# A change to a kernel

A Trainium2 kernel in raw Bass. Each change is traced through the code before it is run; then its result is given, and at the end why.

## The inputs

From the reference program:

~~~python
kernel_name = 'mk_rec_standalone_d1_rec_r8_e1a572'
~~~

The reference program's inputs, by name, type and shape:

~~~text
r_last_memory: float32 [2048, 64]
r_all_memory: float32 [2048, 50, 64]
r_seq_item: int32 [2048, 50]
L0_rec_Wr: float32 [64, 64]
L0_rec_Ur: float32 [64, 64]
L0_rec_Vr_w: float32 [64]
L0_rec_Vr_b: float32 []
~~~

## The kernel

This version passes the check below. Lines that stand in the diff are not repeated here, as marked.

~~~python
from contextlib import ExitStack
import concourse.bass as bass
from concourse import mybir
F32 = mybir.dt.float32
BF16 = mybir.dt.bfloat16
I32 = mybir.dt.int32
ALU = mybir.AluOpType
ACT = mybir.ActivationFunctionType
AX = mybir.AxisListType
BATCH, SEQ, HID, ITEMS = 2048, 50, 64, 5000
P = 128
PAIR = 2 * SEQ
# ... lines 13 to 19 stand in the diff
ROWS = 2 * MAJORS
# ... lines 21 to 29 stand in the diff
KINDS = 5
X_PIECES = ((0, 4), (4, 8), (8, GROUPS))
STORES = 3
def chunks_of(g):
    return range(4 * g, min(4 * g + 4, CHUNKS))
def kind_of(g):
    return g % 2 if g < 6 else 2 if g == 6 else 3 + (g - 7) % 2
def group_at(j, slot, lag):
    at = slot - lag
    if -HEAD <= at < GROUPS - HEAD:
        s, g = j + 1, at + HEAD
    elif at >= HEAD_SLOT:
        s, g = j + 2, at - HEAD_SLOT
    else:
        return None
# ... lines 45 to 50 stand in the diff
    return number(s, g) - (1 if g else 0)
def wait(eng, sem, value):
    if not isinstance(value, int) or value > 0:
        eng.wait_ge(sem, value)
def steps(eng, last, body, first=0):
    for j in range(first):
        body(j)
    with eng.Fori(first, last) as j:
        body(j)
    for j in range(last, SUPERS):
        body(j)
def build(nc, last_memory, all_memory, seq_item, Wr, Ur, Vr_w, Vr_b, out):
    x_dram = all_memory.rearrange("(t p r) s h -> t p (r s h)", p=P, r=2)
    last_dram = last_memory.rearrange("(t p r) h -> p t (r h)", p=P, r=2)
    item_dram = seq_item.rearrange("(t p r) s -> p t (r s)", p=P, r=2)
    out_rows = out.rearrange("(t i g r) n -> t i r g n", i=SLOTS, g=BATCH_PAIRS, r=2)
    with ExitStack() as ctx:
        def sb(name, shape, dt=F32):
            return ctx.enter_context(nc.sbuf_tensor(name, shape, dt))
        def bank(name):
            return ctx.enter_context(nc.psum_tensor(name, [P, 512], F32))
        def sem(name):
            return ctx.enter_context(nc.semaphore(name))
        ident = sb("ident", [P, P])
        w_nat = sb("w_nat", [HID, 2, P])
        w_t = sb("w_t", [P, 2, HID])
        v_col = sb("v_col", [P, 1])
        v_w = sb("v_w", [P, 4, 32])
        vb_col = sb("vb_col", [P, 1])
        iota_a = sb("iota_a", [P, ROWS], BF16)
# ... lines 81 to 87 stand in the diff
        it_code = sb("it_code", [P, SUPERS, PAIR])
        it_minor = sb("it_minor", [P, SUPERS, PAIR])
        codes_t = sb("codes_t", [PAIR, SUPERS, 2, P], BF16)
        x = sb("x", [P, PAIR * HID])
        xt = sb("xt", [P, KINDS, 2, 512])
        h = sb("h", [P, 2, 512])
        s_sb = sb("s_sb", [P, 512])
        sc = sb("sc", [P, PAIR])
        sc_max = sb("sc_max", [P, 2])
        sc_sub = sb("sc_sub", [P, PAIR])
        e = sb("e", [P, PAIR])
        e_sum = sb("e_sum", [P, 2])
        e_inv = sb("e_inv", [P, 2])
        prob = sb("prob", [P, PAIR])
        prob_t = sb("prob_t", [PAIR, P])
        rest1 = sb("rest1", [PAIR, P])
        rest2 = sb("rest2", [PAIR, P])
        ones = sb("ones", [PAIR, P])
# ... lines 106 to 137 stand in the diff
        h_ready = sem("h_ready")
        h_used = sem("h_used")
        s_ready = sem("s_ready")
        st_full = sem("st_full")
        softmax_step = sem("softmax_step")
        e_ready = sem("e_ready")
        pt_full = sem("pt_full")
# ... lines 145 to 150 stand in the diff
        out_ready = sem("out_ready")
        stored = [sem(f"stored{i}") for i in range(STAGES)]
        block = ctx.enter_context(nc.Block())
        @block.sync
        def _(sp):
            def load_x(s, piece):
                g0, g1 = X_PIECES[piece]
                lo, hi = 4 * g0 * P, min(4 * g1, CHUNKS) * P
                sp.dma_start(x[:, lo:hi], x_dram[s, :, lo:hi]).then_inc(x_loaded[piece], 16)
            def reload_x(s, piece):
                if isinstance(s, int) and s >= SUPERS:
                    return
                sp.wait_ge(xt_full, number(s - 1, X_PIECES[piece][1]))
                load_x(s, piece)
            def fill_last(s, row):
                for half in range(2):
# ... lines 167 to 173 stand in the diff
                        copy(1, 0, 4, 0, fill_0)
                        copy(2, 0, 1, 0, fill_0)
                        copy(2, 1, 4, 1, fill_0)
                    else:
                        copy(3, 0, 4, 1, fill_1)
                        copy(4, 0, 4, 1, fill_1)
            def refill_last(s, row):
                if isinstance(s, int) and s >= SUPERS:
                    return
                sp.wait_ge(a_full, number(s - 1, GROUPS if row else 7))
                fill_last(s, row)
            def body(j, scatter=True):
                for slot in range(SLOTS):
                    if slot == 4:
                        reload_x(j + 2, 2)
                    if slot == 5:
# ... lines 190 to 196 stand in the diff
                              .then_inc(stored[buf], 16)
                        sp.dma_start(out_rows[j, slot, :, :, WHOLE * RUN:ITEMS],
                                     stage[buf][WHOLE:ROWS:MAJORS, :, 0:TAIL]).then_inc(stored[buf], 16)
                    if slot == HEAD_SLOT + 4:
                        reload_x(j + 3, 0)
# ... lines 202 to 223 stand in the diff
            body(-1, scatter=False)
            steps(sp, SUPERS - 3, body)
            for buf in range(STAGES):
                sp.wait_ge(stored[buf], 16 * STORES * SUPERS * (SLOTS // STAGES))
        @block.gpsimd
        def _(pool):
            pool.memset(v_w[:, :, :], 0.0).then_inc(zeroed, 1)
            pool.memset(ident[:, :], 0.0).then_inc(consts, 1)
            pool.wait_ge(consts, 1)
            pool.affine_select(out=ident[:, :], in_=ident[:, :], compare_op=ALU.not_equal, fill=1.0, base=0,
                               pattern=[[-1, P]], channel_multiplier=1).then_inc(consts, 1)
            pool.memset(ones[:, :], 1.0)
            pool.iota(iota_a[:, :], pattern=[[1, ROWS]], base=0, channel_multiplier=0,
                      allow_small_or_imprecise_dtypes=True)
            pool.iota(iota_b[:, :], pattern=[[1, RUN]], base=0, channel_multiplier=0,
                      allow_small_or_imprecise_dtypes=True).then_inc(consts, 1)
            def body(j):
                s = j + 1
# ... lines 242 to 248 stand in the diff
                pool.wait_ge(part_step, 5 * s + 2)
                pool.tensor_tensor(parts[:, 1, :], rest1[:, :], ones[:, :], ALU.mult).then_inc(part_step, 1)
                pool.wait_ge(part_step, 5 * s + 3)
                pool.tensor_tensor(rest2[:, :], rest1[:, :], parts[:, 1, :], ALU.subtract).then_inc(part_step, 1)
                pool.wait_ge(part_step, 5 * s + 4)
                pool.tensor_tensor(parts[:, 2, :], rest2[:, :], ones[:, :], ALU.mult).then_inc(part_step, 1)
            pool.wait_ge(consts, 3)
            body(-1)
            steps(pool, SUPERS - 1, body)
        @block.scalar
# ... lines 259 to 279 stand in the diff
                        act.activation(s_sb[:, :], s_ps[:, :], ACT.Identity, bias=vb_col[:, 0:1]).then_inc(s_ready, 1)
                    if chain and slot == 10:
                        act.wait_ge(softmax_step, 6 * s + 3)
                        act.activation(e[:, :], sc_sub[:, :], ACT.Exp).then_inc(e_ready, 1)
                    if chain and slot == 12:
                        act.wait_ge(pt_full, s + 1)
                        wait(act, part_step, 5 * s)
                        act.activation(prob_t[:, :], misc_ps[0:PAIR, 0:P], ACT.Copy).then_inc(pt_ready, 1)
                    if (at := group_at(j, slot, 2)) is not None:
                        g, n = at[1], len(chunks_of(at[1])) * P
                        act.wait_ge(a_full, number(*at) + 1)
# ... lines 291 to 343 stand in the diff
                for t in range(4):
                    for_j = 4 if t < 3 else 1
                    for_c = 4 if t < 3 else 2
                    src = misc_ps[:, :].rearrange("p (c j m) -> p j c m", c=4, j=4)
                    dst = sc[:, 32 * t:32 * t + 8 * for_j if t < 3 else PAIR]
                    ins = dve.tensor_copy(dst.rearrange("p (j c m) -> p j c m", j=for_j, c=for_c),
                                          src[:, 0:for_j, 0:for_c, 2 * t:2 * t + 2])
                ins.then_inc(softmax_step, 1)
                by_row = lambda ap: ap[:, :].rearrange("p (r s) -> p r s", r=2)
                dve.wait_ge(softmax_step, 6 * s + 1)
                dve.tensor_reduce(sc_max[:, :], by_row(sc), AX.X, ALU.max).then_inc(softmax_step, 1)
                dve.wait_ge(softmax_step, 6 * s + 2)
                dve.tensor_tensor(by_row(sc_sub), by_row(sc), sc_max[:, :].unsqueeze(2).to_broadcast((P, 2, SEQ)),
                                  ALU.subtract).then_inc(softmax_step, 1)
            def softmax_tail(s):
                by_row = lambda ap: ap[:, :].rearrange("p (r s) -> p r s", r=2)
                dve.wait_ge(e_ready, s + 1)
                dve.tensor_reduce(e_sum[:, :], by_row(e), AX.X, ALU.add).then_inc(softmax_step, 1)
                dve.wait_ge(softmax_step, 6 * s + 4)
                dve.reciprocal(e_inv[:, :], e_sum[:, :]).then_inc(softmax_step, 1)
                dve.wait_ge(softmax_step, 6 * s + 5)
# ... lines 365 to 417 stand in the diff
                for half in range(2):
# ... lines 419 to 427 stand in the diff
        def _(pe):
            def transpose(dst, src):
                return pe.transpose(dst, src, ident[0:src.shape[0], 0:src.shape[0]])
            def body(j, scatter=True, slots=range(SLOTS)):
# ... lines 432 to 437 stand in the diff
                        if g == 0:
                            wait(pe, s_ready, at[0])
                        strip = slice(32 * (g % 4), 32 * (g % 4) + 32)
                        pe.matmul(s_ps[strip, 0:n], v_w[:, g // 4, :], h[:, g % 2, 0:n], start=g < 4,
                                  stop=g + 4 >= GROUPS, skip_group_check=True).then_inc(h_used, 1)
                    if (at := group_at(j, slot, 0)) is not None:
                        g = at[1]
# ... lines 445 to 457 stand in the diff
                            pe.wait_ge(fill_1, 16 * 4 * (at[0] + 1))
                        wait(pe, h_ready, freed(*at))
                        for half in range(2):
                            ins = pe.matmul(a_ps[g % 2][HID * half:HID * (half + 1), 0:n], w_t[:, half, :],
# ... lines 462 to 477 stand in the diff
                        wait(pe, pt_ready, s)
                        for c in range(4):
                            ins = transpose(misc_ps[:, c * P:(c + 1) * P], s_sb[:, c * P:(c + 1) * P])
                        ins.then_inc(st_full, 1)
                    if chain and slot == 11:
                        pe.wait_ge(softmax_step, 6 * s + 6)
                        transpose(misc_ps[0:PAIR, 0:P], prob[:, :]).then_inc(pt_full, 1)
            pe.wait_ge(consts, 2)
            pe.wait_ge(w_loaded, 4 * 16)
            for k in range(2):
# ... lines 488 to 509 stand in the diff
def kernel(**inputs):
    import numpy as np
    import concourse.bacc as bacc
    from concourse.bass_utils import run_bass_kernel_spmd
    nc = bacc.Bacc("TRN2", target_bir_lowering=False, num_devices=1)
    names = ["r_last_memory", "r_all_memory", "r_seq_item", "L0_rec_Wr", "L0_rec_Ur", "L0_rec_Vr_w", "L0_rec_Vr_b"]
    arrays, args = {}, []
    for name in names:
        a = np.ascontiguousarray(inputs[name])
        if a.ndim == 0:
            a = a.reshape(1)
        arrays[name] = a
        args.append(nc.dram_tensor(name, a.shape, mybir.dt.from_np(a.dtype), kind="ExternalInput").ap())
    out = nc.dram_tensor("out", (BATCH, ITEMS), F32, kind="ExternalOutput").ap()
    build(nc, *args, out)
    r = run_bass_kernel_spmd(nc, [arrays], core_ids=[0])
    return r.results[0]["out"]
~~~

## The check

Each version is built for the chip and then run in the instruction-level simulator with its race detector on. The run must end, and the outputs must be finite and agree with the reference within bounds. A version can fail by a data race, a semaphore race, a deadlock, NaN or inf, wrong values, a read of memory that it has not written, or a refusal by the build. The simulator fills memory that was never written with NaN and refuses most reads of bytes that still belong to an earlier tile.

## Change 1, to the kernel above

~~~diff
--- before.py
+++ after.py
@@ -13,7 +13,7 @@
 SUPERS = BATCH // (2 * P)
 CHUNKS = PAIR // 2
 GROUPS = -(-CHUNKS // 4)
-RUN = 130
+RUN = 128
 MAJORS = -(-ITEMS // RUN)
 WHOLE = ITEMS // RUN
 TAIL = ITEMS - WHOLE * RUN
@@ -21,9 +21,12 @@
 PARTS = 3
 BATCH_PAIRS = 8
 SLOTS = P // BATCH_PAIRS
-UNITS = (3, 3, 2)
-NU = len(UNITS)
-AB = 8
+UNIT = 4
+NU = BATCH_PAIRS // UNIT
+OUT_BANKS = 3
+PLAIN = 16
+LEAD = 12
+AB = 4
 STAGES = 4
 HEAD = 9
 HEAD_SLOT = SLOTS - HEAD
@@ -45,6 +48,11 @@
     if isinstance(j, int) and not 0 <= s < SUPERS:
         return None
     return s, g
+def unit_before(i):
+    if i >= OUT_BANKS:
+        return i - OUT_BANKS
+    units = NU * SLOTS
+    return max(k for k in range(units) if k % OUT_BANKS == i) - units
 def number(s, g):
     return GROUPS * s + g
 def freed(s, g):
@@ -81,7 +89,7 @@
         iota_b = sb("iota_b", [P, RUN], BF16)
         last_in = sb("last_in", [P, SUPERS, P])
         last_nat = sb("last_nat", [P, SUPERS, 2, 2, HID])
-        last_t = sb("last_t", [P, 2, SUPERS, P])
+        last_t = sb("last_t", [P, SUPERS, 2, P])
         item = sb("item", [P, SUPERS, PAIR], I32)
         it_f = sb("it_f", [P, SUPERS, PAIR])
         it_neg = sb("it_neg", [P, SUPERS, PAIR])
@@ -106,32 +114,35 @@
         parts = sb("parts", [PAIR, PARTS, P], BF16)
         parts2 = sb("parts2", [PAIR, P, PARTS, 2], BF16)
         codes2 = sb("codes2", [PAIR, 2, P, 2], BF16)
-        oh = sb("oh", [PAIR, 2, BATCH_PAIRS, ROWS], BF16)
         a_w = [sb(f"a_w{i}", [PAIR, BATCH_PAIRS, PARTS, ROWS], BF16) for i in range(AB)]
-        b_w = [sb(f"b_w{i}", [PAIR, BATCH_PAIRS, RUN], BF16) for i in range(AB)]
+        oh = [sb(f"oh{i}", [PAIR, BATCH_PAIRS, ROWS], BF16) for i in range(PLAIN)]
+        b_w = [sb(f"b_w{i}", [PAIR, BATCH_PAIRS, RUN], BF16) for i in range(PLAIN)]
         stage = [sb(f"stage{i}", [ROWS, BATCH_PAIRS, RUN]) for i in range(STAGES)]
         xt_ps = bank("xt_ps")
         a_ps = [bank(f"a_ps{i}") for i in range(2)]
         s_ps = bank("s_ps")
         misc_ps = bank("misc_ps")
-        out_ps = [bank(f"out_ps{i}") for i in range(NU)]
-        SETUP_BANKS = [*a_ps, *out_ps[0:2]]
+        out_ps = [bank(f"out_ps{i}") for i in range(OUT_BANKS)]
+        SETUP_BANKS = [*out_ps, s_ps]
         zeroed = sem("zeroed")
         consts = sem("consts")
         w_loaded = sem("w_loaded")
         small_loaded = sem("small_loaded")
         last_loaded = sem("last_loaded")
+        rest_loaded = sem("rest_loaded")
         item_loaded = sem("item_loaded")
         last_twice = sem("last_twice")
         v_ready = sem("v_ready")
         setup_ps = sem("setup_ps")
         setup_sb = sem("setup_sb")
+        last_rest = sem("last_rest")
         item_step = sem("item_step")
         codes_ps = sem("codes_ps")
         codes_sb = sem("codes_sb")
         x_loaded = [sem(f"x_loaded{i}") for i in range(len(X_PIECES))]
         xt_full = sem("xt_full")
-        xt_ready = sem("xt_ready")
+        xt_low = sem("xt_low")
+        xt_high = sem("xt_high")
         fill_0 = sem("fill_0")
         fill_1 = sem("fill_1")
         a_full = sem("a_full")
@@ -145,6 +156,7 @@
         pt_ready = sem("pt_ready")
         part_step = sem("part_step")
         spread = sem("spread")
+        codes_spread = sem("codes_spread")
         oh_ready = sem("oh_ready")
         ab_ready = sem("ab_ready")
         out_full = sem("out_full")
@@ -167,7 +179,7 @@
                     part = slice(HID * (1 - half), HID * (2 - half))
                     def copy(tile, c0, c1, r, done):
                         dst = xt[part, tile, half, c0 * P:c1 * P].rearrange("p (c q) -> p c q", q=P)
-                        src = last_t[part, r, s, :].unsqueeze(1).to_broadcast((HID, c1 - c0, P))
+                        src = last_t[part, s, r, :].unsqueeze(1).to_broadcast((HID, c1 - c0, P))
                         sp.dma_start(dst, src).then_inc(done, 16)
                     if row == 0:
                         copy(0, 0, 4, 0, fill_0)
@@ -190,7 +202,7 @@
                         refill_last(j + 2, 1)
                     if scatter:
                         buf = slot % STAGES
-                        sp.wait_ge(out_ready, NU + NU * (SLOTS * j + slot + 1))
+                        sp.wait_ge(out_ready, OUT_BANKS + NU * (SLOTS * j + slot + 1))
                         for r in range(2):
                             rows = out_rows[j, slot, r, :, 0:WHOLE * RUN].rearrange("g (m c) -> m g c", c=RUN)
                             sp.dma_start(rows, stage[buf][MAJORS * r:MAJORS * r + WHOLE, :, :])\
@@ -202,22 +214,24 @@
                     if slot == HEAD_SLOT + 8:
                         reload_x(j + 3, 1)
                         refill_last(j + 3, 0)
-            sp.dma_start(last_in[:, :, :], last_dram).then_inc(last_loaded, 16)
+            sp.dma_start(last_in[:, 0, :], last_dram[:, 0, :]).then_inc(last_loaded, 16)
             for k, pair_of in enumerate(((Ur, Wr), (Wr, Ur))):
                 for half, w in enumerate(pair_of):
                     sp.dma_start(w_nat[:, k, HID * half:HID * (half + 1)], w).then_inc(w_loaded, 16)
             load_x(0, 0)
+            sp.dma_start(last_in[:, 1:SUPERS, :], last_dram[:, 1:SUPERS, :]).then_inc(rest_loaded, 16)
             for r in range(2):
                 sp.dma_start(v_col[HID * r:HID * (r + 1), :], Vr_w.rearrange("(h a) -> h a", a=1))\
                   .then_inc(small_loaded, 16)
             sp.dma_start(vb_col[:, :], Vr_b.rearrange("(b a) -> b a", a=1).to_broadcast((P, 1)))\
               .then_inc(small_loaded, 16)
+            sp.wait_ge(setup_sb, 2)
+            fill_last(0, 0)
             load_x(0, 1)
             sp.dma_start(item[:, :, :], item_dram).then_inc(item_loaded, 16)
+            fill_last(0, 1)
             load_x(0, 2)
-            sp.wait_ge(setup_sb, 5)
-            fill_last(0, 0)
-            fill_last(0, 1)
+            sp.wait_ge(last_rest, len(SETUP_BANKS))
             reload_x(1, 0)
             reload_x(1, 1)
             refill_last(1, 0)
@@ -242,7 +256,7 @@
                 if isinstance(s, int) and s >= SUPERS:
                     return
                 pool.wait_ge(pt_ready, s + 1)
-                wait(pool, spread, 2 * s)
+                wait(pool, spread, s)
                 pool.tensor_tensor(parts[:, 0, :], prob_t[:, :], ones[:, :], ALU.mult).then_inc(part_step, 1)
                 pool.wait_ge(part_step, 5 * s + 1)
                 pool.tensor_tensor(rest1[:, :], prob_t[:, :], parts[:, 0, :], ALU.subtract).then_inc(part_step, 1)
@@ -259,21 +273,25 @@
         def _(act):
             act.wait_ge(setup_ps, 1)
             act.activation(w_t[:, :, :], misc_ps[:, 0:P], ACT.Copy).then_inc(setup_sb, 1)
-            for k, ps in enumerate(SETUP_BANKS):
-                act.wait_ge(setup_ps, 2 + k)
-                act.activation(last_t[:, k // 2, 4 * (k % 2):4 * (k % 2) + 4, :], ps[:, :], ACT.Copy)\
-                   .then_inc(setup_sb, 1)
+            act.wait_ge(setup_ps, 2)
+            act.activation(last_t[:, 0, :, :], a_ps[0][:, 0:2 * P], ACT.Copy).then_inc(setup_sb, 1)
             def body(j, scatter=True, slots=range(SLOTS)):
                 s = j + 1
                 chain = not isinstance(s, int) or 0 <= s < SUPERS
                 for slot in slots:
+                    if not scatter and slot < SUPERS // 2:
+                        act.wait_ge(codes_ps, slot + 1)
+                        act.activation(codes_t[:, 2 * slot:2 * slot + 2, :, :], out_ps[slot % OUT_BANKS][0:PAIR, :],
+                                       ACT.Copy).then_inc(codes_sb, 1)
                     if (at := group_at(j, slot, 0)) is not None:
                         g, n = at[1], len(chunks_of(at[1])) * P
                         act.wait_ge(xt_full, number(*at) + 1)
                         wait(act, a_full, freed(*at))
-                        act.activation(xt[0:HID, kind_of(g), 0, 0:n], xt_ps[0:HID, 0:n], ACT.Copy)
-                        act.activation(xt[HID:P, kind_of(g), 1, 0:n], xt_ps[HID:P, 0:n], ACT.Copy)\
-                           .then_inc(xt_ready, 1)
+                        act.activation(xt[0:HID, kind_of(g), 0, 0:n], xt_ps[0:HID, 0:n], ACT.Copy)\
+                           .then_inc(xt_low, 1)
+                        if scatter:
+                            act.activation(xt[HID:P, kind_of(g), 1, 0:n], xt_ps[HID:P, 0:n], ACT.Copy)\
+                               .then_inc(xt_high, 1)
                     if chain and slot == 7:
                         act.wait_ge(h_used, number(s, GROUPS))
                         wait(act, st_full, s)
@@ -291,53 +309,50 @@
                         wait(act, h_used, freed(*at))
                         act.activation(h[:, g % 2, 0:n], a_ps[g % 2][:, 0:n], ACT.Tanh).then_inc(h_ready, 1)
                     if scatter:
-                        buf, at_pair = slot % STAGES, 0
+                        buf = slot % STAGES
                         wait(act, stored[buf], 16 * STORES * ((SLOTS // STAGES) * j + slot // STAGES))
-                        for u, n in enumerate(UNITS):
-                            act.wait_ge(out_full, NU * AB + NU * (SLOTS * j + slot) + u + 1)
-                            act.activation(stage[buf][:, at_pair:at_pair + n, :], out_ps[u][0:ROWS, 0:n * RUN],
+                        for u in range(NU):
+                            act.wait_ge(out_full, NU * PLAIN + NU * (SLOTS * j + slot) + u + 1)
+                            act.activation(stage[buf][:, UNIT * u:UNIT * (u + 1), :],
+                                           out_ps[(NU * slot + u) % OUT_BANKS][0:ROWS, 0:UNIT * RUN],
                                            ACT.Copy).then_inc(out_ready, 1)
-                            at_pair += n
             body(-2, scatter=False, slots=range(HEAD_SLOT, SLOTS))
-            for t in range(SUPERS):
-                act.wait_ge(codes_ps, t + 1)
-                act.activation(codes_t[:, t, :, :], out_ps[t % NU][0:PAIR, 0:2 * P], ACT.Copy).then_inc(codes_sb, 1)
-            act.sem_inc(out_ready, NU)
             body(-1, scatter=False)
+            act.wait_ge(codes_sb, SUPERS // 2)
+            act.sem_inc(out_ready, OUT_BANKS)
             steps(act, SUPERS - 2, body, first=1)
         @block.vector
         def _(dve):
-            def item_math():
-                done = [0]
-                def link(ins):
-                    done[0] += 1
-                    ins.then_inc(item_step, 1)
-                    return done[0]
-                dve.wait_ge(item_loaded, 16)
-                link(dve.tensor_copy(it_f[:, :, :], item[:, :, :]))
-                dve.wait_ge(item_step, done[0])
-                link(dve.tensor_scalar(it_neg[:, :, :], it_f[:, :, :], 0.0, float(ITEMS), ALU.is_lt, ALU.mult))
-                dve.wait_ge(item_step, done[0])
-                link(dve.tensor_tensor(it_f[:, :, :], it_f[:, :, :], it_neg[:, :, :], ALU.add))
-                dve.wait_ge(item_step, done[0])
-                link(dve.tensor_scalar(it_f[:, :, :], it_f[:, :, :], -1.0, float(MAJORS * RUN), ALU.max, ALU.min))
-                dve.wait_ge(item_step, done[0])
-                link(dve.tensor_scalar(it_neg[:, :, :], it_f[:, :, :], 1.0 / RUN, -(RUN - 1) / (2.0 * RUN),
-                                       ALU.mult, ALU.add))
-                dve.wait_ge(item_step, done[0])
-                link(dve.tensor_scalar(it_neg[:, :, :], it_neg[:, :, :], ROUND, None, ALU.add))
-                dve.wait_ge(item_step, done[0])
-                link(dve.tensor_scalar(it_neg[:, :, :], it_neg[:, :, :], -ROUND, 0.0, ALU.add, ALU.max))
-                dve.wait_ge(item_step, done[0])
-                link(dve.tensor_scalar(it_neg[:, :, :], it_neg[:, :, :], float(MAJORS - 1), None, ALU.min))
-                dve.wait_ge(item_step, done[0])
-                flat = "p t q -> p (t q)"
-                link(dve.scalar_tensor_tensor(it_minor[:, :, :].rearrange(flat), it_neg[:, :, :].rearrange(flat),
-                                              -float(RUN), it_f[:, :, :].rearrange(flat), ALU.mult, ALU.add))
-                dve.tensor_copy(it_code[:, :, 0:SEQ], it_neg[:, :, 0:SEQ])
-                link(dve.tensor_scalar(it_code[:, :, SEQ:PAIR], it_neg[:, :, SEQ:PAIR], float(MAJORS), None,
-                                       ALU.add))
-                assert done[0] == ITEM_STEPS
+            def item_math(k):
+                f, t = it_f[:, :, :], it_neg[:, :, :]
+                if k == 0:
+                    dve.wait_ge(item_loaded, 16)
+                    dve.tensor_copy(f, item[:, :, :]).then_inc(item_step, 1)
+                    return
+                dve.wait_ge(item_step, k)
+                if k == 1:
+                    ins = dve.tensor_scalar(t, f, 0.0, float(ITEMS), ALU.is_lt, ALU.mult)
+                elif k == 2:
+                    ins = dve.tensor_tensor(f, f, t, ALU.add)
+                elif k == 3:
+                    ins = dve.tensor_scalar(f, f, -1.0, float(MAJORS * RUN), ALU.max, ALU.min)
+                elif k == 4:
+                    ins = dve.tensor_scalar(t, f, 1.0 / RUN, -(RUN - 1) / (2.0 * RUN), ALU.mult, ALU.add)
+                elif k == 5:
+                    ins = dve.tensor_scalar(t, t, ROUND, None, ALU.add)
+                elif k == 6:
+                    ins = dve.tensor_scalar(t, t, -ROUND, 0.0, ALU.add, ALU.max)
+                elif k == 7:
+                    ins = dve.tensor_scalar(t, t, float(MAJORS - 1), None, ALU.min)
+                elif k == 8:
+                    flat = "p t q -> p (t q)"
+                    ins = dve.scalar_tensor_tensor(it_minor[:, :, :].rearrange(flat), t.rearrange(flat), -float(RUN),
+                                                   f.rearrange(flat), ALU.mult, ALU.add)
+                else:
+                    assert k == ITEM_STEPS - 1
+                    dve.tensor_copy(it_code[:, :, 0:SEQ], t[:, :, 0:SEQ])
+                    ins = dve.tensor_scalar(it_code[:, :, SEQ:PAIR], t[:, :, SEQ:PAIR], float(MAJORS), None, ALU.add)
+                ins.then_inc(item_step, 1)
             def softmax_head(s):
                 dve.wait_ge(st_full, s + 1)
                 wait(dve, softmax_step, 6 * s)
@@ -365,53 +380,83 @@
                 wait(dve, pt_full, s)
                 dve.tensor_tensor(by_row(prob), by_row(e), e_inv[:, :].unsqueeze(2).to_broadcast((P, 2, SEQ)),
                                   ALU.mult).then_inc(softmax_step, 1)
-            def spread_parts(j):
-                dve.wait_ge(part_step, 5 * (j + 1))
-                wait(dve, ab_ready, SLOTS * j)
+            def spread_parts(s):
+                dve.wait_ge(part_step, 5 * (s + 1))
+                wait(dve, ab_ready, SLOTS * s)
                 dve.tensor_copy(parts2[:, :, :, :],
                                 parts[:, :, :].rearrange("k c q -> k q c").unsqueeze(3)
                                 .to_broadcast((PAIR, P, PARTS, 2))).then_inc(spread, 1)
+                dve.wait_ge(spread, s + 1)
+            def spread_codes(s):
+                wait(dve, oh_ready, SLOTS * s)
                 dve.tensor_copy(codes2[:, :, :, :],
-                                codes_t[:, j, :, :].unsqueeze(3).to_broadcast((PAIR, 2, P, 2))).then_inc(spread, 1)
-                dve.wait_ge(spread, 2 * (j + 1))
-            def make_ab(j, i):
-                n = SLOTS * j + i
+                                codes_t[:, s, :, :].unsqueeze(3).to_broadcast((PAIR, 2, P, 2)))\
+                   .then_inc(codes_spread, 1)
+                dve.wait_ge(codes_spread, s + 1)
+            def make_plain(s, i):
+                n = SLOTS * s + i
                 pairs = slice(BATCH_PAIRS * i, BATCH_PAIRS * (i + 1))
                 kg = (PAIR, BATCH_PAIRS)
                 dve.wait_ge(out_full, NU * (n + 1))
                 two = "k (m a) -> k m a"
+                ib = iota_b[0:PAIR, :].rearrange(two, a=2).unsqueeze(1).to_broadcast((*kg, RUN // 2, 2))
+                minor = codes2[:, 1, pairs, :].unsqueeze(2).to_broadcast((*kg, RUN // 2, 2))
+                dve.tensor_tensor(b_w[i % PLAIN][:, :, :].rearrange("k g (m a) -> k g m a", a=2), ib, minor,
+                                  ALU.is_equal)
                 ia = iota_a[0:PAIR, :].rearrange(two, a=2).unsqueeze(1).to_broadcast((*kg, ROWS // 2, 2))
                 code = codes2[:, 0, pairs, :].unsqueeze(2).to_broadcast((*kg, ROWS // 2, 2))
-                dve.tensor_tensor(oh[:, i % 2, :, :].rearrange("k g (m a) -> k g m a", a=2), ia, code,
+                dve.tensor_tensor(oh[i % PLAIN][:, :, :].rearrange("k g (m a) -> k g m a", a=2), ia, code,
                                   ALU.is_equal).then_inc(oh_ready, 1)
-                ib = iota_b[0:PAIR, :].rearrange(two, a=2).unsqueeze(1).to_broadcast((*kg, RUN // 2, 2))
-                minor = codes2[:, 1, pairs, :].unsqueeze(2).to_broadcast((*kg, RUN // 2, 2))
-                dve.tensor_tensor(b_w[i % AB][:, :, :].rearrange("k g (m a) -> k g m a", a=2), ib, minor,
-                                  ALU.is_equal)
+            def make_a(j, i):
+                n = SLOTS * j + i
+                pairs = slice(BATCH_PAIRS * i, BATCH_PAIRS * (i + 1))
                 dve.wait_ge(oh_ready, n + 1)
-                shape = (*kg, PARTS, ROWS // 2, 2)
-                plain = oh[:, i % 2, :, :].rearrange("k g (m a) -> k g m a", a=2).unsqueeze(2).to_broadcast(shape)
+                dve.wait_ge(out_full, NU * (n + 1 + PLAIN - AB))
+                shape = (PAIR, BATCH_PAIRS, PARTS, ROWS // 2, 2)
+                plain = oh[i % PLAIN][:, :, :].rearrange("k g (m a) -> k g m a", a=2).unsqueeze(2).to_broadcast(shape)
                 weight = parts2[:, pairs, :, :].unsqueeze(3).to_broadcast(shape)
                 dve.tensor_tensor(a_w[i % AB][:, :, :, :].rearrange("k g c (m a) -> k g c m a", a=2), plain, weight,
                                   ALU.mult).then_inc(ab_ready, 1)
-            def body(j, scatter=True):
+            def body(j, scatter=True, slots=range(SLOTS)):
                 s = j + 1
                 chain = not isinstance(s, int) or 0 <= s < SUPERS
-                for slot in range(SLOTS):
+                for slot in slots:
+                    if not scatter and (at := group_at(j, slot, 0)) is not None:
+                        g, n = at[1], len(chunks_of(at[1])) * P
+                        dve.wait_ge(xt_full, number(*at) + 1)
+                        wait(dve, a_full, freed(*at))
+                        dve.tensor_copy(xt[HID:P, kind_of(g), 1, 0:n], xt_ps[HID:P, 0:n]).then_inc(xt_high, 1)
+                    if not scatter and j == -2:
+                        item_math(slot - HEAD_SLOT)
+                        if slot == SLOTS - 1:
+                            item_math(ITEM_STEPS - 1)
+                    ahead = slot + LEAD
+                    if chain and ahead == SLOTS:
+                        if not scatter:
+                            dve.wait_ge(codes_sb, SUPERS // 2)
+                        spread_codes(s)
+                    if ahead >= SLOTS and chain:
+                        make_plain(s, ahead - SLOTS)
                     if scatter:
-                        make_ab(j, slot)
+                        if ahead < SLOTS:
+                            make_plain(j, ahead)
+                        make_a(j, slot)
                     if chain and slot == 9:
                         softmax_head(s)
                     if chain and slot == 11:
                         softmax_tail(s)
                     if chain and slot == SLOTS - 1:
                         spread_parts(s)
+            def last_copy(first, last):
+                for r in range(2):
+                    ins = dve.tensor_copy(last_nat[:, first:last, r, :, :],
+                                          last_in[:, first:last, HID * r:HID * (r + 1)].unsqueeze(2)
+                                          .to_broadcast((P, last - first, 2, HID)))
+                ins.then_inc(last_twice, 1)
             dve.wait_ge(last_loaded, 16)
-            for r in range(2):
-                ins = dve.tensor_copy(last_nat[:, :, r, :, :],
-                                      last_in[:, :, HID * r:HID * (r + 1)].unsqueeze(2)
-                                      .to_broadcast((P, SUPERS, 2, HID)))
-            ins.then_inc(last_twice, 1)
+            last_copy(0, 1)
+            dve.wait_ge(rest_loaded, 16)
+            last_copy(1, SUPERS)
             dve.wait_ge(zeroed, 1)
             dve.wait_ge(small_loaded, 48)
             for t in range(4):
@@ -419,9 +464,14 @@
                     rows = slice(HID * half, HID * (half + 1))
                     ins = dve.tensor_copy(v_w[rows, t, 2 * t + half:2 * t + half + 1], v_col[rows, 0:1])
             ins.then_inc(v_ready, 1)
-            item_math()
+            for k, ps in enumerate(SETUP_BANKS):
+                dve.wait_ge(setup_ps, 3 + k)
+                first = 1 + 2 * k
+                n = min(2, SUPERS - first)
+                dve.tensor_copy(last_t[:, first:first + n, :, :],
+                                ps[:, 0:2 * n * P].rearrange("p (t r q) -> p t r q", t=n, r=2)).then_inc(last_rest, 1)
+            body(-2, scatter=False, slots=range(HEAD_SLOT, SLOTS))
             dve.wait_ge(consts, 3)
-            dve.wait_ge(codes_sb, SUPERS)
             body(-1, scatter=False)
             steps(dve, SUPERS - 2, body)
         @block.tensor
@@ -432,6 +482,13 @@
                 s = j + 1
                 chain = not isinstance(s, int) or 0 <= s < SUPERS
                 for slot in slots:
+                    if not scatter and slot < SUPERS // 2:
+                        ps = out_ps[slot % OUT_BANKS]
+                        if slot >= OUT_BANKS:
+                            pe.wait_ge(codes_sb, slot - OUT_BANKS + 1)
+                        for k, codes in enumerate((it_code, it_minor) * 2):
+                            ins = transpose(ps[0:PAIR, k * P:(k + 1) * P], codes[:, 2 * slot + k // 2, :])
+                        ins.then_inc(codes_ps, 1)
                     if (at := group_at(j, slot, 3)) is not None:
                         g, n = at[1], len(chunks_of(at[1])) * P
                         pe.wait_ge(h_ready, number(*at) + 1)
@@ -445,13 +502,15 @@
                         for piece, (g0, _) in enumerate(X_PIECES):
                             if g == g0:
                                 pe.wait_ge(x_loaded[piece], 16 * (at[0] + 1))
-                        wait(pe, xt_ready, number(*at))
+                        wait(pe, xt_low, number(*at))
+                        wait(pe, xt_high, number(*at))
                         for k, c in enumerate(chunks_of(g)):
                             ins = transpose(xt_ps[:, k * P:(k + 1) * P], x[:, c * P:(c + 1) * P])
                         ins.then_inc(xt_full, 1)
                     if (at := group_at(j, slot, 1)) is not None:
                         g, n = at[1], len(chunks_of(at[1])) * P
-                        pe.wait_ge(xt_ready, number(*at) + 1)
+                        pe.wait_ge(xt_low, number(*at) + 1)
+                        pe.wait_ge(xt_high, number(*at) + 1)
                         if kind_of(g) <= 2:
                             pe.wait_ge(fill_0, 16 * 8 * (at[0] + 1))
                         else:
@@ -462,16 +521,16 @@
                                             xt[:, kind_of(g), half, 0:n], start=True, stop=True)
                         ins.then_inc(a_full, 1)
                     if scatter:
-                        buf, pair = slot % AB, 0
                         pe.wait_ge(ab_ready, SLOTS * j + slot + 1)
-                        for u, n in enumerate(UNITS):
-                            pe.wait_ge(out_ready, NU * (SLOTS * j + slot) + u + 1)
-                            for q in range(n):
+                        for u in range(NU):
+                            unit = NU * slot + u
+                            pe.wait_ge(out_ready, OUT_BANKS + NU * SLOTS * j + unit_before(unit) + 1)
+                            for q in range(UNIT):
+                                pair = UNIT * u + q
                                 for part in range(PARTS):
-                                    ins = pe.matmul(out_ps[u][0:ROWS, q * RUN:(q + 1) * RUN],
-                                                    a_w[buf][:, pair, part, :], b_w[buf][:, pair, :],
+                                    ins = pe.matmul(out_ps[unit % OUT_BANKS][0:ROWS, q * RUN:(q + 1) * RUN],
+                                                    a_w[slot % AB][:, pair, part, :], b_w[slot % PLAIN][:, pair, :],
                                                     start=part == 0, stop=part == PARTS - 1)
-                                pair += 1
                             ins.then_inc(out_full, 1)
                     if chain and slot == 8:
                         pe.wait_ge(s_ready, s + 1)
@@ -488,22 +547,22 @@
                 ins = transpose(misc_ps[:, k * HID:(k + 1) * HID], w_nat[:, k, :])
             ins.then_inc(setup_ps, 1)
             pe.wait_ge(last_twice, 1)
+            for r in range(2):
+                ins = transpose(a_ps[0][:, r * P:(r + 1) * P], last_nat[:, 0, r, :, :])
+            ins.then_inc(setup_ps, 1)
+            pe.wait_ge(last_twice, 2)
             for k, ps in enumerate(SETUP_BANKS):
-                for q in range(4):
-                    ins = transpose(ps[:, q * P:(q + 1) * P], last_nat[:, 4 * (k % 2) + q, k // 2, :, :])
+                for q in range(2 * min(2, SUPERS - 1 - 2 * k)):
+                    ins = transpose(ps[:, q * P:(q + 1) * P], last_nat[:, 1 + 2 * k + q // 2, q % 2, :, :])
                 ins.then_inc(setup_ps, 1)
-            pe.wait_ge(setup_sb, 5)
+            pe.sem_inc(out_full, NU * PLAIN)
             pe.wait_ge(v_ready, 1)
-            pe.sem_inc(out_full, NU * AB)
+            pe.wait_ge(setup_sb, 2)
+            pe.wait_ge(last_rest, len(SETUP_BANKS))
             body(-2, scatter=False, slots=range(HEAD_SLOT, SLOTS))
             pe.wait_ge(item_step, ITEM_STEPS)
-            for t in range(SUPERS):
-                if t >= NU:
-                    pe.wait_ge(codes_sb, t - NU + 1)
-                transpose(out_ps[t % NU][0:PAIR, 0:P], it_code[:, t, :])
-                transpose(out_ps[t % NU][0:PAIR, P:2 * P], it_minor[:, t, :]).then_inc(codes_ps, 1)
             body(-1, scatter=False)
-            pe.wait_ge(codes_sb, SUPERS)
+            pe.wait_ge(codes_sb, SUPERS // 2)
             steps(pe, SUPERS - 2, body)
 ROUND = 1.5 * 2.0 ** 23
 ITEM_STEPS = 10
~~~

### Trace

1. The hunks in order.
 - Constants: `RUN` 130→128, `UNIT = 4`, `NU = 2`, `OUT_BANKS = 3`, `PLAIN = 16`, `LEAD = 12`, `AB` 8→4.
 - `unit_before` is new.
 - Buffers: `last_t` is re-laid as [P, 8, 2, 128]; `oh` and `b_w` become 16 buffers each, `a_w` 4.
 - `SETUP_BANKS` becomes `out_ps[0..2]` and `s_ps`.
 - Semaphores: `rest_loaded`, `last_rest` and `codes_spread` are added; `xt_ready` splits into `xt_low` and `xt_high`.
 - SP: split load of `last_in`, earlier fills, new `out_ready` value.
 - Pool: `spread` is counted once per super.
 - ACT: codes copies move into body(-1), and the high half of `xt` is copied only when scattering.
 - DVE: `item_math` is stepped, `make_plain`/`make_a` are separated, and DVE copies the high half during the prologue.
 - PE: codes transposes inside body(-1), rotating output banks, new setup.

2. Shapes. `MAJORS` = ceil(5000/128) = 40, `WHOLE` = 39, `TAIL` = 8, `ROWS` = 80. The tail slice `WHOLE:ROWS:MAJORS` gives rows 39 and 79. Four pairs of 128 columns make 512 fp32, exactly one bank. The clamp to 5120 gives minor 128 under major 39, exact in bf16 and equal to no iota value 0..127; the clamp to -1 gives minor -1. Floor: 127 maps to 0.496→0 and 128 to 0.504→1. The arithmetic holds.

3. Space. `a_w` 15360, `oh` 20480, `b_w` 32768, `stage` 16384 bytes; with the rest about 187.8 kB per partition, against roughly 208 KiB usable. PSUM: 1+2+1+1+3 = 8 banks. Both fit.

4. Setup. PE raises `setup_ps` to 1 (weights), 2 (super 0 into `a_ps[0]`), then 3..6. DVE waits `3 + k`; firsts are 1, 3, 5, 7 with n = 2, 2, 2, 1, matching PE's 4, 4, 4, 2 transposes. Could PE overwrite these banks early? It waits `setup_sb` 2 and `last_rest` 4 before body(-2), covering `a_ps[0]`, `out_ps` and `s_ps`. `last_nat` parts are guarded by `last_twice` 1 and 2, and the two loads have separate semaphores.

5. Fills. Super 0 reads `last_t[:, 0]`, written by ACT; SP has `sp.wait_ge(setup_sb, 2)` first. Supers from 1 up read DVE's copies after `sp.wait_ge(last_rest, len(SETUP_BANKS))`. Can SP block DVE? DVE needs `rest_loaded` and `small_loaded`, both issued before SP's first wait. `item` and the x pieces come before the `last_rest` wait. No cycle appears.

6. Prologue transposes. In body(-2), slots 7..15 are groups 0..8 of super 0. ACT copies partitions 0:64 and DVE 64:128 of `xt_ps`, possibly at once. Is this a bank conflict? The Trainium skill's PSUM page reports different 32-partition quadrants of one bank run clean; these halves share none. PE's next transpose waits both `xt_low` and `xt_high` at `number(*at)`, so both readers are finished. Destination reuse waits `a_full` at `freed(*at)` on each engine: group 2 needs 1, meaning group 0's matmuls finished.

7. Two engines increment `xt_high`. DVE's last is (1, 8), in body(-1) slot 15; ACT's first is (1, 9), in body(0) slot 0. ACT waits `xt_full` 23, which PE gives only after `xt_high` reached 22, all of DVE's increments. Thus the wait cannot be met by the wrong engine, and the write over kind 3 is ordered through `a_full` 21.

8. Item chain. Slots 7..15 run k = 0..8, then k = 9 at slot 15. Each k ≥ 1 waits `item_step` k, so same-engine reads follow completion. `item_loaded` guards k = 0. PE waits `item_step` 10 before body(-1); DVE needs only PE's body(-2) to get there.

9. Codes. PE slots 0..3 write `out_ps` 0, 1, 2, 0; slot 3 waits `codes_sb` 1. Each holds code and minor for two supers, matching `codes_t[:, 2 * slot:2 * slot + 2, :, :]` in element order. DVE waits `codes_sb` 4 at slot 4 before `spread_codes(0)`. ACT reaches its slot 3 copy without needing DVE past slot 3. PE waits `codes_sb` 4 before scattering.

10. Buffer rings. `out_full` starts with 32. `make_plain` for n waits 2(n+1), so slot n-16 is finished, the previous user of `oh[i % 16]` and `b_w`. For super 0, slots 0..11 need at most 24, met by the preset. `make_a` waits 2(n+13), so slot n-4 is finished: right for four buffers. The last, n = 127, needs 280 of a final 288. `b_w` has no increment of its own; the later `oh` write on DVE's FIFO increments, `make_a` waits it, and PE waits `ab_ready`.

11. Does `codes2` change under a reader? Super j's plains 12..15 are built in slots 0..3 of body j; `spread_codes(j+1)` comes at slot 4 after `oh_ready` 16(j+1), covering both reads in every plain. It then waits `codes_spread`. `parts2` is rewritten at slot 15 after `ab_ready` 16s, and pool waits `spread` s before rewriting `parts`.

12. Output banks. `unit_before(0,1,2)` = -2, -1, -3, being units 30, 31, 29 of the previous super, whose indices mod 3 are 0, 1, 2. At j = 0 the waits are 2, 3, 1, met by ACT's increment of 3. Unit 3 waits 4, the evacuation of unit 0. At j = 1, unit 0 waits 34, that is 31 evacuations, through unit 30. ACT names the same bank with `(NU * slot + u) % OUT_BANKS`. SP waits 3 + 2(16j+slot+1), the whole slot. Each q group ends before the next `start`, which clears bits, not data.

13. Steady-state cycle check. At slot 11 DVE needs PE slot 7 finished, then `e_ready` from ACT slot 10, which needs softmax step 3 from DVE slot 9 and evacuation of slot 9, whose `ab_ready` is already given. PE slot 11 finishes its scatter before waiting softmax step 6; its unit 23 needs evacuation of unit 20, in ACT slot 10. DVE slot 15 needs pool, fed by ACT slot 12, after `pt_full` from PE slot 11. No cycle. For j = 7, `chain` is false and only plains 12..15 are made.

14. Weighing. No fault was found. The riskiest new access is the shared read of `xt_ps` by ACT and DVE, closed by disjoint quadrants and by PE's waits on both `xt_low` and `xt_high`. Next is the three-bank rotation across supers, closed by `unit_before`. The forecast is a pass, with residual risk in a checker stricter about sharing a bank.

Verdict before the run: it passes the check (chance of passing: 86 in 100).

### Result

The version passed the check.

## Why change 1 passed

A near version failed with a data race:

~~~text
PsumBankConflict: PSUM bank conflict (core 0): Activation READ(misc_ps) and the earlier PE WRITE(misc_ps) both use PSUM bank 4, partitions 0-31, and nothing orders them: the earlier instruction is PE instruction #4 and engine Activation is only synchronized with PE instructions through #2.
Prior Instruction I-2365 :  PE Matmult out=[dt.float32@misc_ps_set+256:[[512, 128], [1, 128]]] in=[dt.float32@ident_set:[[128, 128], [1, 128]], dt.float32@last_nat_set+128:[[2048, 128], [1, 128]]] start_tensor_calc=True stop_tensor_calc=True is_transpose=True tile_size=(128, 128) tile_position=(0, 0)  update:S[setup_ps]++1
[cut]
~~~

From that version to this one:

~~~diff
--- before.py
+++ after.py
@@ -275,5 +275,5 @@
             act.activation(w_t[:, :, :], misc_ps[:, 0:P], ACT.Copy).then_inc(setup_sb, 1)
             act.wait_ge(setup_ps, 2)
-            act.activation(last_t[:, 0, :, :], misc_ps[:, P:3 * P], ACT.Copy).then_inc(setup_sb, 1)
+            act.activation(last_t[:, 0, :, :], a_ps[0][:, 0:2 * P], ACT.Copy).then_inc(setup_sb, 1)
             def body(j, scatter=True, slots=range(SLOTS)):
                 s = j + 1
@@ -549,5 +549,5 @@
             pe.wait_ge(last_twice, 1)
             for r in range(2):
-                ins = transpose(misc_ps[:, (1 + r) * P:(2 + r) * P], last_nat[:, 0, r, :, :])
+                ins = transpose(a_ps[0][:, r * P:(r + 1) * P], last_nat[:, 0, r, :, :])
             ins.then_inc(setup_ps, 1)
             pe.wait_ge(last_twice, 2)
~~~

The near version broke in setup, where ACT empties one PSUM bank while PE fills the next. After `setup_ps` 1, ACT reads `misc_ps[:, 0:P]` for `w_t`. PE does not wait for that copy: its next wait is `pe.wait_ge(last_twice, 1)`, which only DVE raises, and then it transposes super 0. What keeps this legal is the target `a_ps[0][:, r * P:(r + 1) * P]`, a bank that ACT reads only after `setup_ps` 2. The later reuse of `a_ps[0]` follows `pe.wait_ge(setup_sb, 2)`.

The near version wrote those transposes to `misc_ps[:, (1 + r) * P:(2 + r) * P]`. Its message shows the r = 1 write at `misc_ps_set+256`, reading `last_nat_set+128`, PE instruction #4, against an ACT read of bank 4 with ACT synchronized through #2. The two weight transposes are likely #1 and #2, so the read is likely the `w_t` copy. The columns were disjoint.

The deciding rule is in the Trainium skill's PSUM page and in the message: two engines on one bank and quadrant need an order, whatever the columns.

On a chip. No chip run of this version is shown, and a pass in the simulator leaves that open.

The trace in hindsight. The forecast was right. Recounted: 187,776 bytes per partition; waits 2, 3, 1 for the first three units; 34 for unit 0 at j = 1; 280 of 288 for the last `make_a`.

Step 4 decided setup, but it asked only whether PE overwrites the setup banks later. It did not ask whether PE's super 0 transposes share a bank with ACT's unfinished `w_t` read, which is the near version's fault. Step 14 instead named the shared read of `xt_ps`; the halves lie in different quadrants, as step 6 says, and the passing run settles that checker doubt. The run also settles step 13's search for a cycle.

To carry over. When setup transposes are moved between PSUM banks, check for each PE write whether another engine may still be reading any column of that bank in the same quadrants, and find the wait or the separate bank that keeps them apart.
